# A change to a kernel

A Trainium2 kernel in Tile for eight cores. Each change is traced through the code before it is run; then its result is given, and at the end why.

## The inputs

From the reference program:

~~~python
kernel_name = 'mk_prb_d1_jaxref_r4_ac90a2'
_drawn_inputs = setup_float32
def setup_float32(seed: int=0):
    np.random.seed(seed)
    _w = jnp.asarray
    def _L0_attn_setup():
        import jax, jax.numpy as jnp
        import numpy as np
        EMBED_DIM = 256
        NUM_HEADS = 16
        HEAD_DIM = EMBED_DIM // NUM_HEADS
        B, T = (2, 512)
        key = jax.random.key(0)
        ks = jax.random.split(key, 7)
        s = 0.02
        return {'x': jax.random.normal(ks[0], (B, T, EMBED_DIM), dtype=jnp.float32), 'Wq': jax.random.normal(ks[1], (EMBED_DIM, EMBED_DIM), dtype=jnp.float32) * s, 'bq': jax.random.normal(ks[2], (EMBED_DIM,), dtype=jnp.float32) * s, 'Wkv': jax.random.normal(ks[3], (2 * HEAD_DIM, EMBED_DIM), dtype=jnp.float32) * s, 'bkv': jax.random.normal(ks[4], (2 * HEAD_DIM,), dtype=jnp.float32) * s, 'Wo': jax.random.normal(ks[5], (EMBED_DIM, EMBED_DIM), dtype=jnp.float32) * s, 'bo': jax.random.normal(ks[6], (EMBED_DIM,), dtype=jnp.float32) * s}
    _L0_attn_in = _L0_attn_setup()
    def _L0_ffn_setup():
        import jax, jax.numpy as jnp
        import numpy as np
        from jax import lax
        TOP_K = 1
        key = jax.random.key(0)
        ks = jax.random.split(key, 9)
        B, N, C = (4, 512, 256)
        E, L, R = (6, 100, 16)
        return {'feats': jax.random.normal(ks[0], (B, N, C), jnp.float32), 'A': jax.random.normal(ks[1], (E, L, R), jnp.float32) * 0.05, 'B': jax.random.normal(ks[2], (E, R, C), jnp.float32) * 0.05, 'w_gate': jax.random.normal(ks[3], (C, E), jnp.float32) * 0.02, 'wt_w': jax.random.normal(ks[4], (C, C), jnp.float32) * (1.0 / np.sqrt(C)), 'wt_b': jax.random.normal(ks[5], (C,), jnp.float32) * 0.01, 'wd_w': jax.random.normal(ks[6], (C, C), jnp.float32) * (1.0 / np.sqrt(C)), 'wd_b': jax.random.normal(ks[7], (C,), jnp.float32) * 0.01, 'scale': jnp.full((1,), 0.001, jnp.float32)}
    _L0_ffn_in = _L0_ffn_setup()
    _d = {'L0_attn_x': _L0_attn_in['x'], 'L0_attn_Wq': _L0_attn_in['Wq'], 'L0_attn_bq': _L0_attn_in['bq'], 'L0_attn_Wkv': _L0_attn_in['Wkv'], 'L0_attn_bkv': _L0_attn_in['bkv'], 'L0_attn_Wo': _L0_attn_in['Wo'], 'L0_attn_bo': _L0_attn_in['bo'], 'L0_ffn_A': _L0_ffn_in['A'], 'L0_ffn_B': _L0_ffn_in['B'], 'L0_ffn_w_gate': _L0_ffn_in['w_gate'], 'L0_ffn_wt_w': _L0_ffn_in['wt_w'], 'L0_ffn_wt_b': _L0_ffn_in['wt_b'], 'L0_ffn_wd_w': _L0_ffn_in['wd_w'], 'L0_ffn_wd_b': _L0_ffn_in['wd_b'], 'L0_ffn_scale': _L0_ffn_in['scale']}
    _x0 = _d['L0_attn_x']
    _d['L0_attn_x'] = jax.random.normal(jax.random.fold_in(jax.random.key(0), 1), (16, 512, 256), dtype=_x0.dtype)
    del _x0
    return _d
def setup_float32(seed=0):
    import zlib
    import numpy as np
    out = dict(_drawn_inputs(seed))
    spreads = {}
    factors = {'L0_attn_Wq': 8.0,
     'L0_attn_bq': 8.0,
     'L0_attn_Wkv': 8.0,
     'L0_attn_bkv': 8.0,
     'L0_attn_Wo': 8.0,
     'L0_attn_bo': 5.436,
     'L0_ffn_A': 8.0,
     'L0_ffn_B': 8.0,
     'L0_ffn_w_gate': 8.0,
     'L0_ffn_wt_w': 8.0,
     'L0_ffn_wt_b': 8.0,
     'L0_ffn_wd_w': 8.0,
     'L0_ffn_wd_b': 8.0}
    for name, (base, spread) in spreads.items():
        noise = np.random.default_rng([zlib.crc32(name.encode()), seed]).standard_normal(out[name].shape)
        drawn = base * np.exp(spread * noise) if base else spread * noise
        out[name] = jnp.asarray(drawn.astype(out[name].dtype))
    for name, factor in factors.items():
        out[name] = (out[name] * factor).astype(out[name].dtype)
    return out
def setup_inputs():
    return {k: jnp.asarray(v).astype(jnp.bfloat16) for k, v in setup_float32(0).items()}
~~~

## The kernel

This version passes the check below.

~~~python
from concourse import bass, mybir
from concourse.masks import make_identity
from concourse.kernels.custom_comms.mesh import tile_mesh_allgather_device
BF = mybir.dt.bfloat16
F32 = mybir.dt.float32
ALU = mybir.AluOpType
ACTF = mybir.ActivationFunctionType
AX = mybir.AxisListType
SHIFT = 60.0
BIG = float(2**19)
LOG_TINY = -103.97208
LOG_EPS = -15.942385
def input_shard_spec():
    return {"L0_attn_x": (("core_a", "core_b", "hbm"), None, None)}
def kernel(tc, ins, outs):
    nc = tc.nc
    out = outs[0]
    x = ins["L0_attn_x"]
    with (
        tc.sbuf_pool(name="const", bufs=1) as cp,
        tc.sbuf_pool(name="work", bufs=2) as wp,
        tc.sbuf_pool(name="probs", bufs=4) as pp,
        tc.psum_pool(name="psa", bufs=1) as psa,
        tc.psum_pool(name="psb", bufs=1) as psb,
        tc.psum_pool(name="po", bufs=1) as po,
        tc.psum_pool(name="pm", bufs=2) as pm,
        tc.manual_schedule(),
    ):
        xb = [cp.tile([128, 4, 256], BF, name=f"xb{b}") for b in range(2)]
        xv = [x[b].rearrange("(p t) c -> p t c", t=4) for b in range(2)]
        def load(eng, name, shape, src):
            t = cp.tile(shape, BF, name=name)
            eng.dma_start(t[:], src)
            return t
        nc.sync.dma_start(xb[0][:, 0:2], xv[0][:, 0:2])
        nc.scalar.dma_start(xb[0][:, 2:4], xv[0][:, 2:4])
        kp_ = lambda n: ins[n].rearrange("(k p) e -> p k e", p=128)
        row = lambda ap, n: ap.rearrange("(o c) -> o c", o=1).broadcast_to([n, ap.shape[0]])
        wq = load(nc.sync, "wq", [128, 2, 256], kp_("L0_attn_Wq"))
        wkv = load(nc.scalar, "wkv", [32, 256], ins["L0_attn_Wkv"][:, :])
        nc.scalar.preload_act_table_set("natural_log_exp_and_others")
        braw = cp.tile([32, 16], BF, name="braw")
        nc.sync.dma_start(braw[0:16, :], ins["L0_attn_bq"].rearrange("(h d) -> h d", d=16))
        nc.sync.dma_start(braw[16:17, :], ins["L0_attn_bkv"][0:16].rearrange("(o d) -> o d", o=1))
        bvb = load(nc.sync, "bvb", [128, 16], row(ins["L0_attn_bkv"][16:32], 128))
        At = load(nc.sync, "At", [100, 6, 16], ins["L0_ffn_A"].rearrange("e l r -> l e r"))
        Bt = load(nc.sync, "Bt", [96, 256], ins["L0_ffn_B"].rearrange("e r c -> (e r) c"))
        wt = load(nc.sync, "wt", [128, 2, 256], kp_("L0_ffn_wt_w"))
        wd = load(nc.sync, "wd", [128, 2, 256], kp_("L0_ffn_wd_w"))
        wo = load(nc.sync, "wo", [128, 2, 256], kp_("L0_attn_Wo"))
        scl = load(nc.sync, "scl", [128, 1], row(ins["L0_ffn_scale"], 128))
        wtb = load(nc.sync, "wtb", [128, 2], ins["L0_ffn_wt_b"].rearrange("(k p) -> p k", p=128))
        wdb = load(nc.sync, "wdb", [1, 256], row(ins["L0_ffn_wd_b"], 1))
        bob = load(nc.sync, "bob", [128, 256], row(ins["L0_attn_bo"], 128))
        nc.sync.dma_start(xb[1][:], xv[1])
        wg = load(nc.sync, "wg", [128, 2, 6], kp_("L0_ffn_w_gate"))
        ident = cp.tile([128, 128], BF, name="ident")
        make_identity(nc, ident[:])
        epsb = cp.tile([128, 1], F32, name="epsb")
        nc.vector.memset(epsb[:], 1e-5)
        wqT = cp.tile([128, 2, 16, 32], BF, name="wqT")
        nc.vector.memset(wqT[:], 0.0)
        wkT = cp.tile([128, 2, 4, 32], BF, name="wkT")
        nc.vector.memset(wkT[:], 0.0)
        bpad = cp.tile([32, 4, 32], BF, name="bpad")
        nc.gpsimd.memset(bpad[:], 0.0)
        nc.gpsimd.memset(bpad[:, :, 16:17], 1.0)
        nc.gpsimd.memset(bpad[0:16, :, 16:17], -4.0 * SHIFT)
        wvT = cp.tile([128, 2, 16], BF, name="wvT")
        vaug = [cp.tile([128, 4, 17], BF, name=f"vaug{b}") for b in range(2)]
        nc.vector.memset(vaug[0][:], 1.0)
        nc.vector.memset(vaug[1][:], 1.0)
        nc.gpsimd.tensor_copy(bpad[0:17, :, 0:16],
                              braw[0:17, :].rearrange("p (o d) -> p o d", o=1).broadcast_to([17, 4, 16]))
        bmask = cp.tile([96, 6], BF, name="bmask")
        nc.gpsimd.memset(bmask[:], 1.0)
        nc.gpsimd.affine_select(out=bmask[:], in_=bmask[:], compare_op=ALU.is_ge, fill=0.0, base=0,
                                pattern=[[-16, 6]], channel_multiplier=1)
        nc.gpsimd.affine_select(out=bmask[:], in_=bmask[:], compare_op=ALU.is_ge, fill=0.0, base=15,
                                pattern=[[16, 6]], channel_multiplier=-1)
        AI = cp.tile([128, 6, 100], BF, name="AI")
        nc.gpsimd.memset(AI[96:128], 1.0)
        nc.gpsimd.affine_select(out=AI[96:128], in_=AI[96:128], compare_op=ALU.is_equal, fill=0.0, base=0,
                                pattern=[[-1, 6], [0, 100]], channel_multiplier=1)
        nzm = cp.tile([120, 5], BF, name="nzm")
        nc.gpsimd.memset(nzm[:], 1.0)
        for e in range(6):
            nc.gpsimd.affine_select(out=nzm[:], in_=nzm[:], compare_op=ALU.not_equal, fill=0.0, base=-100 * e,
                                    pattern=[[120, 5]], channel_multiplier=1)
        GA = cp.tile([120, 5, 104], BF, name="GA")
        nc.gpsimd.memset(GA[:], 1.0)
        BW1 = cp.tile([128, 2, 104], BF, name="BW1")
        nc.gpsimd.memset(BW1[:], 0.0)
        e102 = cp.tile([1, 104], BF, name="e102")
        nc.gpsimd.memset(e102[:], 0.0)
        nc.gpsimd.memset(e102[:, 102:103], 1.0)
        zT = [cp.tile([128, 512], BF, name=f"zT{b}") for b in range(2)]
        ewt = cp.tile([128, 4, 6], F32, name="ewt")
        for e in range(6):
            nc.gpsimd.memset(ewt[:, :, e:e + 1], float(6 - e))
        mbs = cp.tile([128, 4, 8], BF, name="mbs")
        nc.gpsimd.memset(mbs[:], 0.0)
        def mt(shape, dt=F32):
            return pm.tile(shape, dt, name="m", tag="m")
        xn = [cp.tile([128, 4, 256], BF, name=f"xn{b}") for b in range(2)]
        xnT = [cp.tile([128, 2, 4, 128], BF, name=f"xnT{b}") for b in range(2)]
        lnst = [cp.tile([128, 4, 6], F32, name=f"lnst{b}") for b in range(2)]
        lnmv = [cp.tile([128, 4, 2], F32, name=f"lnmv{b}") for b in range(2)]
        lnr = [cp.tile([128, 2, 4], F32, name=f"lnr{b}") for b in range(2)]
        def ln_stats(b, t):
            nc.vector.bn_stats(lnst[b][:, t, :], xb[b][:, t, :])
            nc.vector.bn_aggr(lnmv[b][:, t, :], lnst[b][:, t, :])
        def ln_rstd(b, t0, t1):
            nc.scalar.activation(lnr[b][:, 0, t0:t1], lnmv[b][:, t0:t1, 1], ACTF.Ln, bias=epsb[:])
            nc.scalar.activation(lnr[b][:, 1, t0:t1], lnr[b][:, 0, t0:t1], ACTF.Exp, scale=-0.5)
        def ln_norm(b, t):
            nc.vector.tensor_scalar(xn[b][:, t, :], xb[b][:, t, :], lnmv[b][:, t, 0:1], lnr[b][:, 1, t:t + 1],
                                    ALU.subtract, ALU.mult)
        def ln_T(b, h, copy):
            tp = mt([128, 2, 2, 128], BF)
            for t in range(2):
                for k in range(2):
                    nc.tensor.transpose(tp[:, k, t, :], xn[b][:, 2 * h + t, k * 128:(k + 1) * 128], ident[:])
            copy(xnT[b][:, :, 2 * h:2 * h + 2, :], tp[:])
        bqT = cp.tile([128, 16], F32, name="bqT")
        bkT = cp.tile([128, 1], F32, name="bkT")
        tqk = {}
        def prep_q_mm():
            tq = tqk[0] = psa.tile([128, 2, 256], BF, name="tq", tag="sa")
            for k in range(2):
                for o in range(2):
                    nc.tensor.transpose(tq[:, k, o * 128:(o + 1) * 128], wq[:, o, k * 128:(k + 1) * 128], ident[:])
        def prep_q_ev():
            nc.scalar.activation(wqT[:, :, :, 0:16], tqk[0][:].rearrange("p k (h d) -> p k h d", d=16), ACTF.Copy,
                                 scale=0.25)
        def prep_kv_mm():
            tk = tqk[1] = psb.tile([128, 2, 32], BF, name="tk", tag="sb")
            for k in range(2):
                nc.tensor.transpose(tk[:, k, :], wkv[:, k * 128:(k + 1) * 128], ident[0:32, 0:32])
        def prep_kv_ev():
            tk = tqk[1]
            nc.vector.tensor_copy(wkT[:, :, :, 0:16],
                                  tk[:, :, 0:16].rearrange("p k (o d) -> p k o d", o=1).broadcast_to([128, 2, 4, 16]))
            nc.vector.tensor_copy(wvT[:], tk[:, :, 16:32])
        def prep_b():
            tb = po.tile([128, 32], BF, name="tb", tag="o")
            nc.tensor.transpose(tb[:], bpad[:].rearrange("p j d -> p (j d)"), ident[0:32, 0:32])
            nc.vector.tensor_scalar(bqT[:], tb[:, 0:16], 0.25, None, ALU.mult)
            nc.vector.tensor_copy(bkT[:], tb[:, 16:17])
        woT = cp.tile([128, 2, 256], BF, name="woT")
        wdTs = cp.tile([128, 2, 256], BF, name="wdTs")
        wtT = cp.tile([128, 2, 256], BF, name="wtT")
        sclf = cp.tile([128, 1], F32, name="sclf")
        def prep_T(dst, src, scale=None):
            t = mt([128, 2, 256], BF)
            for k in range(2):
                for o in range(2):
                    nc.tensor.transpose(t[:, k, o * 128:(o + 1) * 128], src[:, o, k * 128:(k + 1) * 128], ident[:])
            if scale is None:
                nc.vector.tensor_copy(dst[:], t[:])
            else:
                nc.vector.tensor_scalar(dst[:], t[:], scale, None, ALU.mult)
        AT = cp.tile([96, 100], BF, name="AT")
        BT = cp.tile([128, 2, 96], BF, name="BT")
        BW = cp.tile([104, 256], BF, name="BW")
        wdbs = cp.tile([1, 256], BF, name="wdbs")
        def prep_A():
            ta = mt([96, 100], BF)
            nc.tensor.transpose(ta[:], At[:].rearrange("l e r -> l (e r)"), ident[0:100, 0:100])
            nc.vector.tensor_copy(AT[:], ta[:])
            nc.gpsimd.tensor_tensor(AI[0:96], AT[:].rearrange("p (o l) -> p o l", o=1).broadcast_to([96, 6, 100]),
                                    bmask[:].rearrange("p (e o) -> p e o", o=1).broadcast_to([96, 6, 100]), ALU.mult)
        def prep_GA():
            tg = mt([120, 5, 102], BF)
            for i in range(5):
                nc.tensor.transpose(tg[:, i, :], AI[0:102].rearrange("p e l -> p (e l)")[:, i * 120:(i + 1) * 120],
                                    ident[0:102, 0:102])
            nc.vector.tensor_tensor(GA[:, :, 0:102], tg[:],
                                    nzm[:].rearrange("p (i o) -> p i o", o=1).broadcast_to([120, 5, 102]), ALU.mult)
        def prep_B():
            tb = mt([128, 2, 96], BF)
            for k in range(2):
                nc.tensor.transpose(tb[:, k, :], Bt[:, k * 128:(k + 1) * 128], ident[0:96, 0:96])
            nc.vector.tensor_copy(BT[:], tb[:])
        def prep_BW1():
            t = mt([128, 2, 96])
            for d in range(2):
                for c in range(2):
                    nc.tensor.matmul(t[:, d, :], wtT[:, c, d * 128:(d + 1) * 128], BT[:, c, :],
                                     start=c == 0, stop=c == 1)
            nc.vector.tensor_copy(BW1[:, :, 0:96], t[:])
            nc.gpsimd.tensor_copy(BW1[:, :, 96:102],
                                  wtb[:].rearrange("p (k o) -> p k o", o=1).broadcast_to([128, 2, 6]))
            nc.gpsimd.tensor_scalar(wdbs[:], wdb[:], sclf[0:1, :], None, ALU.mult)
        def prep_BW():
            t = mt([104, 256])
            for d in range(2):
                nc.tensor.matmul(t[:], BW1[:, d, :], wdTs[:, d, :], start=d == 0, stop=False)
            nc.tensor.matmul(t[:], e102[:], wdbs[:], start=False, stop=True)
            nc.vector.tensor_copy(BW[:], t[:])
        kT = [cp.tile([128, 4, 128], BF, name=f"kT{b}") for b in range(2)]
        def kproj(b, h, act):
            kp = mt([128, 2, 128])
            for k in range(2):
                nc.tensor.matmul(kp[:].rearrange("p a s -> p (a s)"), wkT[:, k].rearrange("p j d -> p (j d)"),
                                 xnT[b][:, k, 2 * h:2 * h + 2].rearrange("p a s -> p (a s)"), start=k == 0, stop=k == 1)
            if act:
                nc.scalar.activation(kT[b][:, 2 * h:2 * h + 2], kp[:], ACTF.Identity, bias=bkT[:])
            else:
                nc.vector.tensor_scalar(kT[b][:, 2 * h:2 * h + 2], kp[:], bkT[:], None, ALU.add)
        def vproj(b):
            vps = mt([128, 4, 16])
            for c in range(4):
                for k in range(2):
                    nc.tensor.matmul(vps[:, c, :], xnT[b][:, k, c, :], wvT[:, k, :], start=k == 0, stop=k == 1)
            nc.vector.tensor_tensor(vaug[b][:, :, 0:16], vps[:],
                                    bvb[:].rearrange("p (o d) -> p o d", o=1).broadcast_to([128, 4, 16]), ALU.add)
        qst = {}
        qps = {}
        def qmm(b, tau, half):
            if half == 0:
                qps[b, tau] = mt([128, 32, 4, 4])
            qp = qps[b, tau]
            for hq in (2 * half, 2 * half + 1):
                for k in range(2):
                    for j in range(4):
                        nc.tensor.matmul(qp[32 * j:32 * j + 32].rearrange("p gi t h -> p t gi h")[:, :, :, hq],
                                         wqT[:, k, 4 * hq + tau, :], xnT[b][:, k, :, 32 * j:32 * j + 32],
                                         start=k == 0, stop=k == 1)
        def qev(b, tau, h0, h1):
            if h0 == 0:
                qst[b, tau] = wp.tile([128, 512], BF, name="qs")
            qv = qps[b, tau][:].rearrange("p gi t h -> p (gi t) h")
            sv = qst[b, tau][:].rearrange("p (a h) -> p a h", h=4)
            bv = bqT[:].rearrange("p (o h t) -> p o h t", o=1, t=4)[:, :, :, tau]
            nc.vector.tensor_tensor(sv[:, :, h0:h1], qv[:, :, h0:h1], bv[:, :, h0:h1].broadcast_to([128, 128, h1 - h0]),
                                    ALU.add)
        rzall = cp.tile([128, 2, 4, 16], F32, name="rzall")
        outsb = cp.tile([128, 8, 256], BF, name="outsb")
        r1 = cp.tile([128, 8, 256], F32, name="r1")
        gb = cp.tile([128, 4, 256], F32, name="gb")
        obs, ons, chs = {}, {}, {}
        def scores(unit, wide):
            pool, tag, n = (psa, "sa", 3) if wide else (psb, "sb", 2)
            s = pool.tile([128, n, 512], F32, name=tag, tag=tag)
            for i, (b, tau, c, j) in enumerate(unit):
                nc.tensor.matmul(s[:, i, :], kT[b][32 * j:32 * j + 32, c, :], qst[b, tau][32 * j:32 * j + 32, :],
                                 start=True, stop=True)
            p = pp.tile([128, n, 512], BF, name="p" + tag, tag="p" + tag)
            m = len(unit)
            nc.scalar.activation(p[:, 0:m], s[:, 0:m], ACTF.Exp)
            return [(sl, p, i) for i, sl in enumerate(unit)]
        def pv(sl, p, i):
            b, tau, c, j = sl
            first = c == 0 and j == 0
            if first:
                obs[b, tau] = po.tile([128, 16, 17], F32, name="ob", tag="o")
            ob = obs[b, tau]
            for g in range(4):
                nc.tensor.matmul(ob[:, 4 * j + g, :], p[:, i, g * 128:(g + 1) * 128], vaug[b][:, c, :],
                                 start=first and g == 0, stop=c == 3, skip_group_check=True)
        def norm(b, tau):
            ob = obs[b, tau]
            rz = rzall[:, b, tau, :]
            nc.vector.reciprocal(rz, ob[:, :, 16])
            on = wp.tile([128, 16, 16], BF, name="on")
            nc.vector.tensor_tensor(on[:], ob[:, :, 0:16],
                                    rz.rearrange("p (h o) -> p h o", o=1).broadcast_to([128, 16, 16]), ALU.mult)
            ons[b, tau] = on
        def chainT(b, tau):
            on = ons[b, tau]
            tp = mt([128, 2, 128], BF)
            for k in range(2):
                nc.tensor.transpose(tp[:, k, :], on[:].rearrange("p h d -> p (h d)")[:, k * 128:(k + 1) * 128], ident[:])
            oT = wp.tile([128, 2, 128], BF, name="oT")
            nc.vector.tensor_copy(oT[:], tp[:])
            chs[b, tau] = oT
        def chainO(b, tau):
            oT = chs[b, tau]
            ap_ = mt([128, 512])
            for k in range(2):
                nc.tensor.matmul(ap_[:, 0:256], oT[:, k, :], woT[:, k, :], start=k == 0, stop=k == 1)
            dst = r1 if b == 0 else outsb
            nc.vector.tensor_tensor(dst[:, b * 4 + tau, :], ap_[:, 0:256], r1[:, b * 4 + tau, :], ALU.add)
        def resid(b, t):
            i8 = b * 4 + t
            nc.gpsimd.tensor_tensor(r1[:, i8, :], xb[b][:, t, :], xn[b][:, t, :], ALU.add)
            nc.gpsimd.tensor_tensor(r1[:, i8, :], r1[:, i8, :], bob[:], ALU.add)
        def fin0(t):
            nc.gpsimd.tensor_tensor(outsb[:, t, :], r1[:, t, :], gb[:, t, :], ALU.add)
        rzf = cp.tile([128, 8], F32, name="rzf")
        pf = [cp.tile([120, 5, 4, 128], BF, name=f"pf{b}") for b in range(2)]
        GT = [cp.tile([104, 4, 128], BF, name=f"GT{b}") for b in range(2)]
        bc6 = lambda ap: ap.rearrange("p (t o) -> p t o", o=1).broadcast_to([128, 4, 6])
        def ffn_zT(b):
            z = mt([96, 512])
            for k in range(2):
                nc.tensor.matmul(z[:], BT[:, k, :], xnT[b][:, k].rearrange("p a s -> p (a s)"),
                                 start=k == 0, stop=k == 1)
            nc.vector.tensor_copy(zT[b][0:96, :], z[:])
        def ffn_gate1(b):
            gl = mt([128, 4, 6])
            for t in range(4):
                for k in range(2):
                    nc.tensor.matmul(gl[:, t, :], xnT[b][:, k, t, :], wg[:, k, :], start=k == 0, stop=k == 1)
            m1 = wp.tile([128, 4], F32, name="m1")
            nc.vector.tensor_reduce(m1[:], gl[:], AX.X, ALU.max)
            eq = wp.tile([128, 4, 6], F32, name="eq")
            nc.vector.tensor_tensor(eq[:], gl[:], bc6(m1[:]), ALU.is_ge)
            nc.vector.tensor_tensor(eq[:], eq[:], ewt[:], ALU.mult)
            m2 = wp.tile([128, 4], F32, name="m2")
            nc.vector.tensor_reduce(m2[:], eq[:], AX.X, ALU.max)
            nc.vector.tensor_tensor(eq[:], eq[:], bc6(m2[:]), ALU.is_equal)
            nc.vector.tensor_scalar(mbs[:, :, 0:6], eq[:], 1.0, BIG, ALU.subtract, ALU.mult)
        def ffn_gate2(b):
            mtp = mt([8, 4, 128], BF)
            for t in range(4):
                nc.tensor.transpose(mtp[:, t, :], mbs[:, t, :], ident[:])
            nc.vector.tensor_copy(zT[b][96:104, :], mtp[:].rearrange("p t s -> p (t s)"))
        AIf = AI[0:102].rearrange("p e l -> p (e l)")
        def ffn_scores(b, part):
            i0, n, pool, tag = ((0, 3, psa, "sa"), (3, 2, psb, "sb"))[part]
            s = pool.tile([128, n, 512], F32, name=tag, tag=tag)
            for ii in range(n):
                i = i0 + ii
                nc.tensor.matmul(s[0:120, ii, :], AIf[:, i * 120:(i + 1) * 120], zT[b][0:102, :],
                                 start=True, stop=True)
            nc.scalar.activation(pf[b][:, i0:i0 + n], s[0:120, 0:n, :].rearrange("p i (a s) -> p i a s", a=4),
                                 ACTF.Exp, scale=1.0 / 16.0)
        gns = {}
        def ffn_G(b):
            g = mt([128, 4, 104])
            for t in range(4):
                for i in range(5):
                    nc.tensor.matmul(g[:, t, :], pf[b][:, i, t, :], GA[:, i, :], start=i == 0, stop=i == 4)
            rz = rzf[:, 4 * b:4 * b + 4]
            nc.vector.reciprocal(rz, g[:, :, 102])
            gn = wp.tile([128, 4, 104], BF, name="gn")
            nc.vector.tensor_tensor(gn[:], g[:], rz.rearrange("p (t o) -> p t o", o=1).broadcast_to([128, 4, 104]),
                                    ALU.mult)
            gns[b] = gn
        def ffn_GT(b):
            gt = mt([104, 4, 128], BF)
            for t in range(4):
                nc.tensor.transpose(gt[:, t, :], gns[b][:, t, :], ident[:])
            nc.vector.tensor_copy(GT[b][:], gt[:])
        def ffn_out(b, t):
            i8 = b * 4 + t
            u = mt([128, 256])
            for k in range(2):
                nc.tensor.matmul(u[:], xnT[b][:, k, t, :], wdTs[:, k, :], start=k == 0, stop=False)
            nc.tensor.matmul(u[:], GT[b][0:103, t, :], BW[0:103, :], start=False, stop=True)
            a = wp.tile([128, 256], F32, name="a")
            nc.vector.tensor_scalar(a[:], u[:], LOG_TINY, LOG_EPS - LOG_TINY, ALU.is_lt, ALU.mult)
            g = gb[:, t, :] if b == 0 else wp.tile([128, 256], F32, name="g")[:]
            nc.vector.scalar_tensor_tensor(g, u[:], LOG_TINY, a[:], ALU.max, ALU.add)
            if b == 1:
                nc.gpsimd.tensor_tensor(r1[:, i8, :], r1[:, i8, :], g, ALU.add)
        prep_q_mm()
        prep_kv_mm()
        for t in range(4):
            ln_stats(0, t)
            if t % 2:
                ln_rstd(0, t - 1, t + 1)
        prep_q_ev()
        for h in range(2):
            ln_norm(0, 2 * h)
            ln_norm(0, 2 * h + 1)
            if h == 0:
                prep_kv_ev()
            ln_T(0, h, nc.scalar.copy if h == 0 else nc.vector.tensor_copy)
        prep_b()
        kproj(0, 0, True)
        qmm(0, 0, 0)
        qev(0, 0, 0, 2)
        qmm(0, 0, 1)
        qev(0, 0, 2, 4)
        H = {}
        def at(b, u, *fns):
            H.setdefault((b, u), []).extend(fns)
        def wd_prep():
            nc.vector.tensor_copy(sclf[:], scl[:])
            prep_T(wdTs, wd, sclf[:])
        L = lambda f, *a: (lambda: f(*a))
        cp_v = nc.vector.tensor_copy
        def q_at(b, u, tau, bb=None):
            bb = b if bb is None else bb
            at(b, u, L(qmm, bb, tau, 0))
            at(b, u + 1, L(qmm, bb, tau, 1), L(qev, bb, tau, 0, 4))
        at(0, 0, L(kproj, 0, 1, False), L(vproj, 0))
        at(0, 1, prep_A, prep_B)
        at(0, 2, prep_GA)
        q_at(0, 3, 1)
        at(0, 5, L(prep_T, wtT, wt))
        at(0, 6, L(prep_T, woT, wo))
        at(0, 7, wd_prep)
        at(0, 8, prep_BW1, *[L(resid, 0, t) for t in range(4)])
        q_at(0, 9, 2)
        at(0, 10, L(ln_stats, 1, 0), L(ln_stats, 1, 1))
        at(0, 11, prep_BW, L(ffn_gate1, 0), L(ln_stats, 1, 2), L(ln_stats, 1, 3), L(ln_rstd, 1, 0, 4))
        at(0, 12, L(ffn_zT, 0))
        at(0, 13, L(ffn_gate2, 0), L(ln_norm, 1, 0), L(ln_norm, 1, 1))
        q_at(0, 15, 3)
        at(0, 14, L(ln_norm, 1, 2), L(ln_norm, 1, 3))
        at(0, 17, L(ln_T, 1, 0, cp_v))
        at(0, 18, L(ln_T, 1, 1, cp_v))
        at(0, 19, L(kproj, 1, 0, False), L(kproj, 1, 1, False))
        at(0, 20, L(vproj, 1), *[L(resid, 1, t) for t in range(4)])
        at(0, 21, L(ffn_scores, 0, 0), L(ffn_scores, 0, 1))
        q_at(0, 22, 0, 1)
        at(0, 24, L(ffn_G, 0))
        at(1, 0, L(ffn_GT, 0))
        at(1, 1, L(ffn_gate1, 1))
        at(1, 2, L(ffn_out, 0, 0))
        q_at(1, 3, 1)
        at(1, 4, L(ffn_gate2, 1))
        at(1, 5, L(ffn_out, 0, 1))
        at(1, 6, L(ffn_zT, 1))
        at(1, 7, L(ffn_out, 0, 2))
        at(1, 8, L(ffn_out, 0, 3), *[L(fin0, t) for t in range(4)])
        q_at(1, 9, 2)
        at(1, 11, L(ffn_scores, 1, 0), L(ffn_scores, 1, 1))
        at(1, 13, L(ffn_G, 1))
        q_at(1, 15, 3)
        at(1, 17, L(ffn_GT, 1))
        at(1, 18, L(ffn_out, 1, 0))
        at(1, 20, L(ffn_out, 1, 1))
        at(1, 22, L(ffn_out, 1, 2))
        at(1, 23, L(ffn_out, 1, 3))
        LAG = 2
        pending = []
        later = []
        gu = 0
        for b in range(2):
            slots = [(b, tau, c, j) for tau in range(4) for c in range(4) for j in range(4)]
            u = 0
            while slots:
                n = (3, 2)[u % 2]
                unit, slots = slots[:n], slots[n:]
                new = scores(unit, u % 2 == 0)
                held = None
                while pending and pending[0][0] <= gu - LAG:
                    sl = pending[0][1]
                    if held and sl[:2] != held:
                        break
                    pv(*pending.pop(0)[1:])
                    if sl[2] == 3 and sl[3] == 3:
                        held = sl[:2]
                        norm(*held)
                        later.append([1, L(chainT, *held)])
                        later.append([2, L(chainO, *held)])
                for f in H.get((b, u), []):
                    f()
                for it in later:
                    if it[0] == 0:
                        it[1]()
                    it[0] -= 1
                later = [it for it in later if it[0] >= 0]
                pending += [(gu, *e) for e in new]
                u += 1
                gu += 1
        while pending:
            pv(*pending.pop(0)[1:])
        norm(1, 3)
        chainT(1, 3)
        chainO(1, 3)
        every = cp.tile([128, 8, 2048], BF, name="every")
        tile_mesh_allgather_device(tc, every[:], outsb[:].rearrange("p a c -> p (a c)"), "R P F -> S P R F",
                                   replica_groups=[list(range(8))])
        for r in range(8):
            eng = (nc.sync, nc.scalar)[r % 2]
            eng.dma_start(out[2 * r:2 * r + 2].rearrange("b (p t) c -> p b t c", t=4),
                          every[:, r, :].rearrange("p (b t c) -> p b t c", b=2, t=4))
~~~

## The check

Each version is built for the chip and then run in the instruction-level simulator with its race detector on. The run must end, and the outputs must be finite and agree with the reference within bounds. A version can fail by a data race, a semaphore race, a deadlock, NaN or inf, wrong values, a read of memory that it has not written, or a refusal by the build. The simulator fills memory that was never written with NaN and refuses most reads of bytes that still belong to an earlier tile. Tile gives a tile its slot at its first write; tiles of one tag take their slots in the order in which the code first writes them, while other ready work may be reordered; a deadlock over slots is found when the kernel is built.

## Change 1, to the kernel above

~~~diff
--- before.py
+++ after.py
@@ -10,6 +10,7 @@
 BIG = float(2**19)
 LOG_TINY = -103.97208
 LOG_EPS = -15.942385
+COLS_PER_SLOT = 440.0
 def input_shard_spec():
     return {"L0_attn_x": (("core_a", "core_b", "hbm"), None, None)}
 def kernel(tc, ins, outs):
@@ -54,6 +55,23 @@
         bob = load(nc.sync, "bob", [128, 256], row(ins["L0_attn_bo"], 128))
         nc.sync.dma_start(xb[1][:], xv[1])
         wg = load(nc.sync, "wg", [128, 2, 6], kp_("L0_ffn_w_gate"))
+        wz = cp.tile([128, 512], BF, name="wz")
+        nc.vector.memset(wz[:], 0.0)
+        load_cols = [0.0]
+        def free(ap):
+            n = 1
+            for d in ap.shape[1:]:
+                n *= d
+            return n
+        def mm(o, lhsT, rhs, **kw):
+            load_cols[0] += free(rhs) * lhsT.shape[0] / 128
+            nc.tensor.matmul(o, lhsT, rhs, **kw)
+        def tr(o, i, idn):
+            load_cols[0] += i.shape[0] * i.shape[0] / 128
+            nc.tensor.transpose(o, i, idn)
+        def keep_warm(o, n):
+            for _ in range(n):
+                mm(o, wz[:, 0:128], wz[:], start=True, stop=True)
         ident = cp.tile([128, 128], BF, name="ident")
         make_identity(nc, ident[:])
         epsb = cp.tile([128, 1], F32, name="epsb")
@@ -120,7 +138,7 @@
             tp = mt([128, 2, 2, 128], BF)
             for t in range(2):
                 for k in range(2):
-                    nc.tensor.transpose(tp[:, k, t, :], xn[b][:, 2 * h + t, k * 128:(k + 1) * 128], ident[:])
+                    tr(tp[:, k, t, :], xn[b][:, 2 * h + t, k * 128:(k + 1) * 128], ident[:])
             copy(xnT[b][:, :, 2 * h:2 * h + 2, :], tp[:])
         bqT = cp.tile([128, 16], F32, name="bqT")
         bkT = cp.tile([128, 1], F32, name="bkT")
@@ -129,22 +147,22 @@
             tq = tqk[0] = psa.tile([128, 2, 256], BF, name="tq", tag="sa")
             for k in range(2):
                 for o in range(2):
-                    nc.tensor.transpose(tq[:, k, o * 128:(o + 1) * 128], wq[:, o, k * 128:(k + 1) * 128], ident[:])
+                    tr(tq[:, k, o * 128:(o + 1) * 128], wq[:, o, k * 128:(k + 1) * 128], ident[:])
         def prep_q_ev():
             nc.scalar.activation(wqT[:, :, :, 0:16], tqk[0][:].rearrange("p k (h d) -> p k h d", d=16), ACTF.Copy,
                                  scale=0.25)
         def prep_kv_mm():
             tk = tqk[1] = psb.tile([128, 2, 32], BF, name="tk", tag="sb")
             for k in range(2):
-                nc.tensor.transpose(tk[:, k, :], wkv[:, k * 128:(k + 1) * 128], ident[0:32, 0:32])
+                tr(tk[:, k, :], wkv[:, k * 128:(k + 1) * 128], ident[0:32, 0:32])
         def prep_kv_ev():
             tk = tqk[1]
             nc.vector.tensor_copy(wkT[:, :, :, 0:16],
                                   tk[:, :, 0:16].rearrange("p k (o d) -> p k o d", o=1).broadcast_to([128, 2, 4, 16]))
             nc.vector.tensor_copy(wvT[:], tk[:, :, 16:32])
         def prep_b():
-            tb = po.tile([128, 32], BF, name="tb", tag="o")
-            nc.tensor.transpose(tb[:], bpad[:].rearrange("p j d -> p (j d)"), ident[0:32, 0:32])
+            tb = psb.tile([128, 32], BF, name="tb", tag="sb")
+            tr(tb[:], bpad[:].rearrange("p j d -> p (j d)"), ident[0:32, 0:32])
             nc.vector.tensor_scalar(bqT[:], tb[:, 0:16], 0.25, None, ALU.mult)
             nc.vector.tensor_copy(bkT[:], tb[:, 16:17])
         woT = cp.tile([128, 2, 256], BF, name="woT")
@@ -155,7 +173,7 @@
             t = mt([128, 2, 256], BF)
             for k in range(2):
                 for o in range(2):
-                    nc.tensor.transpose(t[:, k, o * 128:(o + 1) * 128], src[:, o, k * 128:(k + 1) * 128], ident[:])
+                    tr(t[:, k, o * 128:(o + 1) * 128], src[:, o, k * 128:(k + 1) * 128], ident[:])
             if scale is None:
                 nc.vector.tensor_copy(dst[:], t[:])
             else:
@@ -166,27 +184,27 @@
         wdbs = cp.tile([1, 256], BF, name="wdbs")
         def prep_A():
             ta = mt([96, 100], BF)
-            nc.tensor.transpose(ta[:], At[:].rearrange("l e r -> l (e r)"), ident[0:100, 0:100])
+            tr(ta[:], At[:].rearrange("l e r -> l (e r)"), ident[0:100, 0:100])
             nc.vector.tensor_copy(AT[:], ta[:])
             nc.gpsimd.tensor_tensor(AI[0:96], AT[:].rearrange("p (o l) -> p o l", o=1).broadcast_to([96, 6, 100]),
                                     bmask[:].rearrange("p (e o) -> p e o", o=1).broadcast_to([96, 6, 100]), ALU.mult)
         def prep_GA():
             tg = mt([120, 5, 102], BF)
             for i in range(5):
-                nc.tensor.transpose(tg[:, i, :], AI[0:102].rearrange("p e l -> p (e l)")[:, i * 120:(i + 1) * 120],
+                tr(tg[:, i, :], AI[0:102].rearrange("p e l -> p (e l)")[:, i * 120:(i + 1) * 120],
                                     ident[0:102, 0:102])
             nc.vector.tensor_tensor(GA[:, :, 0:102], tg[:],
                                     nzm[:].rearrange("p (i o) -> p i o", o=1).broadcast_to([120, 5, 102]), ALU.mult)
         def prep_B():
             tb = mt([128, 2, 96], BF)
             for k in range(2):
-                nc.tensor.transpose(tb[:, k, :], Bt[:, k * 128:(k + 1) * 128], ident[0:96, 0:96])
+                tr(tb[:, k, :], Bt[:, k * 128:(k + 1) * 128], ident[0:96, 0:96])
             nc.vector.tensor_copy(BT[:], tb[:])
         def prep_BW1():
             t = mt([128, 2, 96])
             for d in range(2):
                 for c in range(2):
-                    nc.tensor.matmul(t[:, d, :], wtT[:, c, d * 128:(d + 1) * 128], BT[:, c, :],
+                    mm(t[:, d, :], wtT[:, c, d * 128:(d + 1) * 128], BT[:, c, :],
                                      start=c == 0, stop=c == 1)
             nc.vector.tensor_copy(BW1[:, :, 0:96], t[:])
             nc.gpsimd.tensor_copy(BW1[:, :, 96:102],
@@ -195,14 +213,14 @@
         def prep_BW():
             t = mt([104, 256])
             for d in range(2):
-                nc.tensor.matmul(t[:], BW1[:, d, :], wdTs[:, d, :], start=d == 0, stop=False)
-            nc.tensor.matmul(t[:], e102[:], wdbs[:], start=False, stop=True)
+                mm(t[:], BW1[:, d, :], wdTs[:, d, :], start=d == 0, stop=False)
+            mm(t[:], e102[:], wdbs[:], start=False, stop=True)
             nc.vector.tensor_copy(BW[:], t[:])
         kT = [cp.tile([128, 4, 128], BF, name=f"kT{b}") for b in range(2)]
         def kproj(b, h, act):
             kp = mt([128, 2, 128])
             for k in range(2):
-                nc.tensor.matmul(kp[:].rearrange("p a s -> p (a s)"), wkT[:, k].rearrange("p j d -> p (j d)"),
+                mm(kp[:].rearrange("p a s -> p (a s)"), wkT[:, k].rearrange("p j d -> p (j d)"),
                                  xnT[b][:, k, 2 * h:2 * h + 2].rearrange("p a s -> p (a s)"), start=k == 0, stop=k == 1)
             if act:
                 nc.scalar.activation(kT[b][:, 2 * h:2 * h + 2], kp[:], ACTF.Identity, bias=bkT[:])
@@ -212,7 +230,7 @@
             vps = mt([128, 4, 16])
             for c in range(4):
                 for k in range(2):
-                    nc.tensor.matmul(vps[:, c, :], xnT[b][:, k, c, :], wvT[:, k, :], start=k == 0, stop=k == 1)
+                    mm(vps[:, c, :], xnT[b][:, k, c, :], wvT[:, k, :], start=k == 0, stop=k == 1)
             nc.vector.tensor_tensor(vaug[b][:, :, 0:16], vps[:],
                                     bvb[:].rearrange("p (o d) -> p o d", o=1).broadcast_to([128, 4, 16]), ALU.add)
         qst = {}
@@ -224,7 +242,7 @@
             for hq in (2 * half, 2 * half + 1):
                 for k in range(2):
                     for j in range(4):
-                        nc.tensor.matmul(qp[32 * j:32 * j + 32].rearrange("p gi t h -> p t gi h")[:, :, :, hq],
+                        mm(qp[32 * j:32 * j + 32].rearrange("p gi t h -> p t gi h")[:, :, :, hq],
                                          wqT[:, k, 4 * hq + tau, :], xnT[b][:, k, :, 32 * j:32 * j + 32],
                                          start=k == 0, stop=k == 1)
         def qev(b, tau, h0, h1):
@@ -240,11 +258,19 @@
         r1 = cp.tile([128, 8, 256], F32, name="r1")
         gb = cp.tile([128, 4, 256], F32, name="gb")
         obs, ons, chs = {}, {}, {}
+        budget = [0.0, 0.0]
         def scores(unit, wide):
             pool, tag, n = (psa, "sa", 3) if wide else (psb, "sb", 2)
             s = pool.tile([128, n, 512], F32, name=tag, tag=tag)
+            budget[0] = max(budget[0] + budget[1] - load_cols[0], -900.0)
+            load_cols[0] = 0.0
+            budget[1] = COLS_PER_SLOT * len(unit)
+            while budget[0] >= 256:
+                keep_warm(s[:, 0, :], 1)
+                budget[0] -= 512
+                load_cols[0] -= 512
             for i, (b, tau, c, j) in enumerate(unit):
-                nc.tensor.matmul(s[:, i, :], kT[b][32 * j:32 * j + 32, c, :], qst[b, tau][32 * j:32 * j + 32, :],
+                mm(s[:, i, :], kT[b][32 * j:32 * j + 32, c, :], qst[b, tau][32 * j:32 * j + 32, :],
                                  start=True, stop=True)
             p = pp.tile([128, n, 512], BF, name="p" + tag, tag="p" + tag)
             m = len(unit)
@@ -257,7 +283,7 @@
                 obs[b, tau] = po.tile([128, 16, 17], F32, name="ob", tag="o")
             ob = obs[b, tau]
             for g in range(4):
-                nc.tensor.matmul(ob[:, 4 * j + g, :], p[:, i, g * 128:(g + 1) * 128], vaug[b][:, c, :],
+                mm(ob[:, 4 * j + g, :], p[:, i, g * 128:(g + 1) * 128], vaug[b][:, c, :],
                                  start=first and g == 0, stop=c == 3, skip_group_check=True)
         def norm(b, tau):
             ob = obs[b, tau]
@@ -271,7 +297,7 @@
             on = ons[b, tau]
             tp = mt([128, 2, 128], BF)
             for k in range(2):
-                nc.tensor.transpose(tp[:, k, :], on[:].rearrange("p h d -> p (h d)")[:, k * 128:(k + 1) * 128], ident[:])
+                tr(tp[:, k, :], on[:].rearrange("p h d -> p (h d)")[:, k * 128:(k + 1) * 128], ident[:])
             oT = wp.tile([128, 2, 128], BF, name="oT")
             nc.vector.tensor_copy(oT[:], tp[:])
             chs[b, tau] = oT
@@ -279,7 +305,7 @@
             oT = chs[b, tau]
             ap_ = mt([128, 512])
             for k in range(2):
-                nc.tensor.matmul(ap_[:, 0:256], oT[:, k, :], woT[:, k, :], start=k == 0, stop=k == 1)
+                mm(ap_[:, 0:256], oT[:, k, :], woT[:, k, :], start=k == 0, stop=k == 1)
             dst = r1 if b == 0 else outsb
             nc.vector.tensor_tensor(dst[:, b * 4 + tau, :], ap_[:, 0:256], r1[:, b * 4 + tau, :], ALU.add)
         def resid(b, t):
@@ -295,14 +321,14 @@
         def ffn_zT(b):
             z = mt([96, 512])
             for k in range(2):
-                nc.tensor.matmul(z[:], BT[:, k, :], xnT[b][:, k].rearrange("p a s -> p (a s)"),
+                mm(z[:], BT[:, k, :], xnT[b][:, k].rearrange("p a s -> p (a s)"),
                                  start=k == 0, stop=k == 1)
             nc.vector.tensor_copy(zT[b][0:96, :], z[:])
         def ffn_gate1(b):
             gl = mt([128, 4, 6])
             for t in range(4):
                 for k in range(2):
-                    nc.tensor.matmul(gl[:, t, :], xnT[b][:, k, t, :], wg[:, k, :], start=k == 0, stop=k == 1)
+                    mm(gl[:, t, :], xnT[b][:, k, t, :], wg[:, k, :], start=k == 0, stop=k == 1)
             m1 = wp.tile([128, 4], F32, name="m1")
             nc.vector.tensor_reduce(m1[:], gl[:], AX.X, ALU.max)
             eq = wp.tile([128, 4, 6], F32, name="eq")
@@ -315,7 +341,7 @@
         def ffn_gate2(b):
             mtp = mt([8, 4, 128], BF)
             for t in range(4):
-                nc.tensor.transpose(mtp[:, t, :], mbs[:, t, :], ident[:])
+                tr(mtp[:, t, :], mbs[:, t, :], ident[:])
             nc.vector.tensor_copy(zT[b][96:104, :], mtp[:].rearrange("p t s -> p (t s)"))
         AIf = AI[0:102].rearrange("p e l -> p (e l)")
         def ffn_scores(b, part):
@@ -323,7 +349,7 @@
             s = pool.tile([128, n, 512], F32, name=tag, tag=tag)
             for ii in range(n):
                 i = i0 + ii
-                nc.tensor.matmul(s[0:120, ii, :], AIf[:, i * 120:(i + 1) * 120], zT[b][0:102, :],
+                mm(s[0:120, ii, :], AIf[:, i * 120:(i + 1) * 120], zT[b][0:102, :],
                                  start=True, stop=True)
             nc.scalar.activation(pf[b][:, i0:i0 + n], s[0:120, 0:n, :].rearrange("p i (a s) -> p i a s", a=4),
                                  ACTF.Exp, scale=1.0 / 16.0)
@@ -332,7 +358,7 @@
             g = mt([128, 4, 104])
             for t in range(4):
                 for i in range(5):
-                    nc.tensor.matmul(g[:, t, :], pf[b][:, i, t, :], GA[:, i, :], start=i == 0, stop=i == 4)
+                    mm(g[:, t, :], pf[b][:, i, t, :], GA[:, i, :], start=i == 0, stop=i == 4)
             rz = rzf[:, 4 * b:4 * b + 4]
             nc.vector.reciprocal(rz, g[:, :, 102])
             gn = wp.tile([128, 4, 104], BF, name="gn")
@@ -342,22 +368,25 @@
         def ffn_GT(b):
             gt = mt([104, 4, 128], BF)
             for t in range(4):
-                nc.tensor.transpose(gt[:, t, :], gns[b][:, t, :], ident[:])
+                tr(gt[:, t, :], gns[b][:, t, :], ident[:])
             nc.vector.tensor_copy(GT[b][:], gt[:])
         def ffn_out(b, t):
             i8 = b * 4 + t
             u = mt([128, 256])
             for k in range(2):
-                nc.tensor.matmul(u[:], xnT[b][:, k, t, :], wdTs[:, k, :], start=k == 0, stop=False)
-            nc.tensor.matmul(u[:], GT[b][0:103, t, :], BW[0:103, :], start=False, stop=True)
+                mm(u[:], xnT[b][:, k, t, :], wdTs[:, k, :], start=k == 0, stop=False)
+            mm(u[:], GT[b][0:103, t, :], BW[0:103, :], start=False, stop=True)
             a = wp.tile([128, 256], F32, name="a")
             nc.vector.tensor_scalar(a[:], u[:], LOG_TINY, LOG_EPS - LOG_TINY, ALU.is_lt, ALU.mult)
             g = gb[:, t, :] if b == 0 else wp.tile([128, 256], F32, name="g")[:]
             nc.vector.scalar_tensor_tensor(g, u[:], LOG_TINY, a[:], ALU.max, ALU.add)
             if b == 1:
                 nc.gpsimd.tensor_tensor(r1[:, i8, :], r1[:, i8, :], g, ALU.add)
+        wu = po.tile([128, 512], F32, name="wu", tag="o")
+        keep_warm(wu[:], 5)
         prep_q_mm()
         prep_kv_mm()
+        keep_warm(wu[:], 3)
         for t in range(4):
             ln_stats(0, t)
             if t % 2:
@@ -396,8 +425,10 @@
         at(0, 7, wd_prep)
         at(0, 8, prep_BW1, *[L(resid, 0, t) for t in range(4)])
         q_at(0, 9, 2)
-        at(0, 10, L(ln_stats, 1, 0), L(ln_stats, 1, 1))
-        at(0, 11, prep_BW, L(ffn_gate1, 0), L(ln_stats, 1, 2), L(ln_stats, 1, 3), L(ln_rstd, 1, 0, 4))
+        at(0, 10)
+        at(0, 9, L(ln_stats, 1, 2), L(ln_stats, 1, 3))
+        at(0, 11, prep_BW, L(ffn_gate1, 0))
+        at(0, 12, L(ln_rstd, 1, 0, 4))
         at(0, 12, L(ffn_zT, 0))
         at(0, 13, L(ffn_gate2, 0), L(ln_norm, 1, 0), L(ln_norm, 1, 1))
         q_at(0, 15, 3)
~~~

### Trace

1. The diff, hunk by hunk.
 - Constant `COLS_PER_SLOT = 440.0`.
 - New tile `wz` in `cp`, [128, 512] bf16, with a memset; counter `load_cols`; helpers `free`, `mm`, `tr`, `keep_warm`.
 - Many `nc.tensor.matmul`/`transpose` calls become `mm`/`tr` with the same operands.
 - `prep_b`: `tb` moves from `po` tag "o" to `psb` tag "sb".
 - `scores`: a budget, and dummy matmuls into `s[:, 0, :]`.
 - Start: `wu`, [128, 512] F32, in `po` tag "o"; 5 dummy matmuls before `prep_q_mm` and 3 after `prep_kv_mm`.
 - Schedule: `at(0, 10)` loses its two `ln_stats` calls; `ln_stats(1, 2)` and `ln_stats(1, 3)` go to step 9; `ln_rstd(1, 0, 4)` goes to step 12.

2. `wz` and the helpers. Who writes `wz` before the first `keep_warm`? `nc.vector.memset(wz[:], 0.0)` covers all 512 columns and is emitted before any matmul; Tile orders the read behind it. The stationary operand `wz[:, 0:128]` is 128 by 128 and the moving operand 128 by 512, both bf16 in SBUF. The output is 128 by 512 fp32, 2048 bytes, exactly one bank, so the one-bank limit of the Trainium skill's PSUM page holds. SBUF grows by 1024 bytes per partition; the largest tile, `every`, takes 32768 bytes, and the rest is far from filling the space.

3. Wrappers. Does `mm` drop an argument? `mm(o, lhsT, rhs, **kw)` passes `start`, `stop` and `skip_group_check` through. `tr(o, i, idn)` passes all three operands. `free(rhs)` multiplies `ap.shape[1:]`: for `xnT[b][:, k, :, 32 * j:32 * j + 32]`, shape [128, 4, 32], it gives 128. All of it is Python arithmetic at build time, and no access moves.

4. Banks and tag "o". The pools take 3 (`sa`), 2 (`sb`), 1 (`o`) and 2 (`m`) banks, 8 in all. `wu` fits the single "o" bank. With `bufs=1`, could `wu` block `ob`? The last access of `wu` is the third matmul of `keep_warm(wu[:], 3)`, issued before any `pv`. The next tile of the tag, `ob`, is first written in `pv`, well after that, so no cycle forms. Nothing reads `wu`, so its values do not matter. The first `pv` of each `(b, tau)` has `start=True` at `g == 0`, which clears the has_written bits left by the dummies over the bank and its four quadrants. Later groups in disjoint columns then find their bits clear and overwrite, as the PSUM page states.

5. `tb` under tag "sb". The first writes in order are `tk` in `prep_kv_mm`, `tb` in `prep_b`, then the narrow `s` of unit 1. `tk` is read by both copies of `prep_kv_ev`, which runs in the `h == 0` trip, before `prep_b`. `tb` is read by `tensor_scalar(bqT...)` and `tensor_copy(bkT...)`, both issued before unit 1. Does anything holding "sb" wait on a later instruction? No; each reader precedes the next tile's first write. The transpose output is 32 bf16 columns in one bank, and with each reader ahead of the next tile's first write no deadlock follows.

6. Dummies in `scores`. At the first unit `budget` is [0, 0] and `load_cols` already exceeds 900: the eight start dummies alone give 8 × 512 = 4096. So `budget[0]` becomes -900, no dummy is issued, and `budget[1]` becomes 440 × 3 = 1320. At unit 1 `budget[0]` is -900 + 1320 less the load of unit 0; the three score matmuls have K = 32 and add 512 × 32/128 = 128 each. When a later unit does exceed 256, each trip subtracts 512, so the loop ends. A dummy writes `s[:, 0, :]` with `start=True`; the real matmul for `i = 0` then writes the same 512 columns with `start=True` on all 128 partitions. The TensorE page states that matmuls start and complete in program order, so the real product overwrites the zeros. The Exp depends on that last writer. Subtracting 512 from `load_cols` only cancels the count taken inside `mm`. This closes.

7. The schedule, batch 1. Before the change, `at(0, 10, L(ln_stats, 1, 0), L(ln_stats, 1, 1))` and the step 11 line covered t = 0, 1, 2, 3. Now `at(0, 10)` extends the list with nothing, and `at(0, 9, L(ln_stats, 1, 2), L(ln_stats, 1, 3))` covers t = 2 and 3. Does another line call `ln_stats(1, 0)` or `ln_stats(1, 1)`? The prologue loop calls `ln_stats(0, t)` only, for batch 0. No other `at` line names `ln_stats`.

8. Who else could write `lnmv[1][:, 0:2, :]`? The only writer of `lnmv` is `nc.vector.bn_aggr(lnmv[b][:, t, :], lnst[b][:, t, :])`, with t = 2 and 3 for b = 1. The tile comes from `cp` with `bufs=1` under its own name, and no memset touches it. The bytes of t = 0 and 1 are therefore never written.

9. The readers. At step 12, `ln_rstd(1, 0, 4)` issues `activation(lnr[b][:, 0, t0:t1], lnmv[b][:, t0:t1, 1], ACTF.Ln, bias=epsb[:])` with t0 = 0 and t1 = 4, so two of its four columns are unwritten. These hold the simulator's NaN fill: Ln gives NaN, and the following Exp gives NaN in `lnr[1][:, 1, 0:2]`. At step 13 `ln_norm(1, 0)` and `ln_norm(1, 1)` subtract the unwritten mean and multiply by NaN, so `xn[1][:, 0:2, :]` is NaN everywhere.

10. Could it be masked before the output? `ln_T(1, 0)` transposes those rows into `xnT[1][:, :, 0:2, :]`, which feeds `kproj(1, 0)`, `qmm` and `vproj`. `resid(1, 0)` also adds `xn[1][:, 0, :]` straight into `r1`, and `chainO` adds `r1` into `outsb`. Nothing filters it.

11. Is the refusal of stale tile bytes met instead? The `cp` tile takes a fresh slot, with no earlier tile of that tag, so these bytes carry the fill and not another tile's data. Part of the tile is written, at t = 2 and 3, before the read, so the tile has a slot and a writer and the build has an ordinary dependency to follow. The event is a read of never-written bytes that shows itself as NaN at the Ln.

12. The other moves close. `ln_rstd` at step 12 follows the stats of step 9 and precedes `ln_norm` at step 13, and `xb[1]` is loaded by `nc.sync.dma_start(xb[1][:], xv[1])`, which Tile orders before the reads.

13. Weighing. The warm-up matmuls, the tag move and the wrappers close. The dropped `ln_stats(1, 0)` and `ln_stats(1, 1)` are certain on every schedule. The forecast is a failure first met at the Ln of `ln_rstd(1, 0, 4)`, as NaN on the way to the output; a report worded as a never-written read is the nearest alternative.

Verdict before the run: it produces NaN or inf (chance of passing: 2 in 100).

### Result

The version read memory that it had not written, or went out of bounds.

~~~text
concourse.bass_interp.WorkerFailure: Worker process crashed during simulation: 1 (exit code 1), 2 (exit code 1), 3 (exit code 1), 4 (exit code 1), 5 (exit code 1), 6 (exit code 1), 7 (exit code 1), 8 (exit code 1)
Worker 1 raised RuntimeError: Attempt to read data for sbuf tensor lnmv1_215 (id: 48) accessed memory that's partially uninitialized
(The other workers' errors are in this exception's `raised`, and on stderr.)
~~~

## Trying a fix

Steps 7 to 9 of the trace found this fault. The message's `lnmv1_215` is `lnmv[1]`: `at(0, 10)` dropped `ln_stats` for t = 0 and 1, so `ln_rstd(1, 0, 4)` at step 12 reads a partly written tile. A repair must supply both calls before that `ln_rstd`.

~~~diff
--- before.py
+++ after.py
@@ -426,5 +426,5 @@
         at(0, 8, prep_BW1, *[L(resid, 0, t) for t in range(4)])
         q_at(0, 9, 2)
-        at(0, 10)
+        at(0, 10, L(ln_stats, 1, 0), L(ln_stats, 1, 1))
         at(0, 9, L(ln_stats, 1, 2), L(ln_stats, 1, 3))
         at(0, 11, prep_BW, L(ffn_gate1, 0))
~~~

With the two calls back at step 10, all four columns of `lnmv[1]` are written before the Ln at step 12 and the normalisations at steps 13 and 14. They take no PSUM and no new tile, and `xb[1]` is loaded earlier. The remaining risk is what the early stop hid: the dummy matmuls into `wu` and `s[:, 0, :]`, and `tb` under tag "sb". The trace's steps 4 to 6 on these hold, so a pass is likely. Chance of passing: 93 in 100.

The patched version passed the check.

The run confirms that the two restored calls close the refused read; the patched version was not run on a chip. The patch cures the fault, since the mean and variance of t = 0 and 1 are computed again before step 12. It takes back one line of the change, the emptied `at(0, 10)`, and keeps the other schedule moves, the dummy matmuls and the move of `tb`. No run tested each of those hunks alone.

## Why change 1 failed

The rule comes from the check: a version can fail by a read of SBUF bytes that nothing has written. Before the change, the four `ln_stats` calls at steps 10 and 11 fed the same Ln with all its columns.

The message names the tensor but no instruction. The Ln is the likely reader, since `ln_norm(1, 0)` comes at step 13 and also needs the `lnr` that the Ln and Exp produce.

The result on a chip would be wrong (not run): leftover bytes would serve as mean and variance for half of batch 1's rows, and `resid` carries `xn` to the output.

The trace in hindsight. The trace found the right cause, but the forecast of NaN was not what the run met: it stopped at a refused read. Steps 7 and 8 decided it, by finding `ln_stats(1, 0)` and `ln_stats(1, 1)` with no caller.

Step 9 is false for this run in "Ln gives NaN": the simulator raised `RuntimeError`, so no NaN result is shown. The NaN that step 9 goes on to put in `lnr[1]` and `xn[1]` was not reached either. Step 11 is false in "shows itself as NaN at the Ln": the read itself was refused. Step 13 is false in "first met at the Ln of `ln_rstd(1, 0, 4)`, as NaN": the never-written read, ranked there as the alternative, came first.

The patched version keeps the warm-up matmuls and the `tb` move, and its pass bears out the verdict of steps 4 to 6 on them for the simulator only.

To carry over. When a change reschedules per-index producer calls, list the indices written before and after, and match them to the range the consumer reads. Where the consumer is an activation such as this Ln and reads an unwritten column of an SBUF tile, expect this simulator to refuse the read before any NaN is reported.
